# A change to a kernel

A Trainium2 kernel in Tile. Each change is traced through the code before it is run; then its result is given, and at the end why.

## The inputs

From the reference program:

~~~python
kernel_name = 'mk_macaron_d1_jaxref_r4_9d5a06'
~~~

The reference program's inputs, by name, type and shape:

~~~text
L0_attn_x: float32 [4, 1024, 256]
L0_attn_lnq_s: float32 [256]
L0_attn_lnq_b: float32 [256]
L0_attn_Wq: float32 [256, 1024]
L0_attn_bq: float32 [1024]
L0_attn_lnk_s: float32 [256]
L0_attn_lnk_b: float32 [256]
L0_attn_Wk: float32 [256, 1024]
L0_attn_bk: float32 [1024]
L0_attn_lnv_s: float32 [256]
L0_attn_lnv_b: float32 [256]
L0_attn_Wv: float32 [256, 1024]
L0_attn_bv: float32 [1024]
L0_attn_Wo: float32 [1024, 256]
L0_attn_bo: float32 [256]
L0_attn_lnm_s: float32 [256]
L0_attn_lnm_b: float32 [256]
L0_attn_W1: float32 [256, 512]
L0_attn_b1: float32 [512]
L0_attn_W2: float32 [512, 256]
L0_attn_b2: float32 [256]
L0_ffn_gate_W: float32 [256, 8]
L0_ffn_W1: float32 [8, 256, 128]
L0_ffn_b1: float32 [8, 128]
L0_ffn_W2: float32 [8, 128, 256]
L0_ffn_b2: float32 [8, 256]
L0_ffn_Ws1: float32 [256, 128]
L0_ffn_bs1: float32 [128]
L0_ffn_Ws2: float32 [128, 256]
L0_ffn_bs2: float32 [256]
L0_ffn_route_scale: float32 []
~~~

## The kernel

This version passes the check below. Parts that the changes do not touch are left out, as marked.

~~~python
import math
import concourse.bass as bass
import concourse.tile as tile
from concourse import mybir, bass_isa
from concourse.masks import make_identity
F32 = mybir.dt.float32
F16 = mybir.dt.float16
I32 = mybir.dt.int32
AF = mybir.ActivationFunctionType
ALU = mybir.AluOpType
AX = mybir.AxisListType
PSUM = bass.MemoryType.PSUM
P = 128
D = 256
S = 1024
NT = S // P
H = 16
HD = 64
NPAIR = H // 2
E = 8
HID = 128
MH = 512
EPS = 1e-5
CX = 4.0
CXA = 0.125
CQK = 2.0
AQK = CXA * CQK
CV = 256.0
AV = CXA * CV
CWO = 32.0
CW1 = 32.0
CG = 16.0
CW2 = 32.0
NOSYNC = mybir.DependencyInfo(mybir.DependencyClass.NoSync, mybir.DependencyReason.DATA)
ORDER = (8, 0, 1, 2, 3, 4, 5, 6, 7)
BC = 0
KEEP = 1
SPL = 1
OD = 4
TQ = 0
BXF = 1
BWQ = 1
QG = 'sync'
QO = 'sync'
JL = 0.3
BX = 2
AHEAD = 1
KW = 8
FILL = 0.75
JOBS = (0.35, 0.35, 0.35, 0.1)
BLD = 2
BU = 3
BGB = 3
BH = 1
BAT = 2
PR = (0, 200, 50)
XP = 1
AP_ = 1
SY = 3
OY = 0
MY = 0
GELU_C = 0.044715
PN = 1
RB = 1
BWO = 1
HACT = (1,)
BPT = 3
BPK = 4
LT = 1
LV = 3
LD = 5
NV = 2
CM = 256.0
class Job:
    def __init__(self, prep, burst, second, after=None, dep=None):
        self.prep, self.burst, self.second = prep, burst, second
        self.after, self.dep, self.done = after, dep, False
class Kernel:
    def __init__(self, tc, a, nb):
        self.tc, self.nc, self.a, self.nb = tc, tc.nc, a, nb
        self.n = 0
        self.fill, self.owed = [], 0.0
        self.jobs, self.job_owed, self.runner, self.idle = [], 0.0, self.run_jobs(), True
        self.behind = None
        self.before, self.since, self.in_gelu = {}, {}, False
        self.held, self.kept = {}, []
        self.paced = []
    def tile(self, pool, shape, dt, tag, **kw):
        self.n += 1
        return pool.tile(shape, dt, tag=tag, name=f"{tag}_{self.n}", **kw)
    def S_(self):
        return self.tile(self.psS, [P, 1024], F32, "S")[:]
    def F_(self):
        return self.tile(self.psF, [P, 512], F32, "F")
    def run(self):
        tc = self.tc
        with tc.tile_pool(name="const", bufs=1) as self.cp, \
             tc.tile_pool(name="main", bufs=1) as self.mp, \
             tc.tile_pool(name="dram", bufs=1, space=bass.MemoryType.DRAM) as self.dp, \
             tc.tile_pool(name="psS", bufs=2, space=PSUM) as self.psS, \
             tc.tile_pool(name="psA", bufs=1, space=PSUM) as self.psA, \
             tc.tile_pool(name="psF", bufs=3, space=PSUM) as self.psF:
            self.x1d = [self.tile(self.dp, [S, D], F32, f"x1d{b}") for b in range(self.nb)]
            self.gd = self.tile(self.dp, [2 * self.nb, E, S], F32, "gd")
            self.av = self.tile(self.psA, [P, 512], F32, "av")
            self.xa, self.h, self.ln1, self.unbiased = {}, {}, {}, []
            with tc.tile_pool(name="setup", bufs=3) as self.sp:
# ... lines 108 to 121 left out
            with tc.tile_pool(name="att", bufs=1) as self.ap:
# ... lines 123 to 125 left out
                self.finish_jobs(self.last)
    def push(self, rank, g):
        at = len(self.fill)
        while at and self.fill[at - 1][0] > rank:
            at -= 1
        self.fill.insert(at, (rank, g))
        return g
    def pump(self, budget, job_budget):
        self.owed += budget
        while self.owed > 0 and self.fill:
            self.step()
        self.owed = min(self.owed, 1.0)
        self.job_owed += job_budget
        while self.job_owed > 0 and not (self.idle and not self.jobs):
            self.job_step()
        self.job_owed = min(self.job_owed, 1.0)
    def step(self):
        item = self.fill[0]
        c = next(item[1], None)
        if c is None:
            self.fill.remove(item)
        else:
            self.owed -= c
    def job_step(self):
        self.job_owed -= next(self.runner)
    def run_jobs(self):
        last = None
        def prep_next():
            if self.jobs and (self.jobs[0].dep is None or self.jobs[0].dep.done):
                next(self.jobs[0].prep, None)
# ... lines 156 to 162 left out
        while True:
# ... lines 164 to 172 left out
            hp = self.tile(self.mp, [P, 2, E + 1, 512], F16, "hp", bufs=BH)
            for c in job.burst(hp):
                yield c
            yield from end()
            for t in range(4):
                for c in job.second(t, hp):
                    for _ in range(max(1, round(c * PN))):
                        prep_next()
                    yield c
            last = job
    def late(self, i, name):
        if name is not None:
            self.tc.add_manual_dep(i.ins, name, NOSYNC, reason="order")
    def tabled(self, out, in_, func, **kw):
        i = self.nc.scalar.activation(out, in_, func, **kw).ins
        gelu = func == AF.Gelu
        if gelu != self.in_gelu:
            self.before, self.since, self.in_gelu = self.since, {}, gelu
        for name in [self.since["last"]] if func != AF.Tanh and "last" in self.since else self.before.values():
            self.tc.add_manual_dep(i, name, NOSYNC, reason="table order")
        self.since[i.name if func == AF.Tanh else "last"] = i.name
    def drain(self, g=None):
        while self.fill and (g is None or any(x[1] is g for x in self.fill)):
            self.step()
    def finish_jobs(self, jobs):
        while not all(j.done for j in jobs):
            self.job_step()
    def finish(self, g):
        for _ in g:
            pass
    def split_w(self, src, scale, col, name, width):
        nc = self.nc
        C = src.shape[1]
        if name is None:
            hi = self.tile(self.sp, [P, C, width], F16, "sph", bufs=2)
            lo = self.tile(self.sp, [P, C, width], F16, "spl", bufs=2)
        else:
            hi = self.cp.tile([P, C, width], F16, tag=name + "h", name=name + "h")
            lo = self.cp.tile([P, C, width], F16, tag=name + "l", name=name + "l")
        eng = nc.gpsimd if C > 1 and width > E and SPL else nc.vector
        def go():
            for c in range(C):
                x = src[:, c, :]
                if col is None and eng is nc.vector:
                    nc.scalar.mul(hi[:, c, :], x, scale)
                    eng.scalar_tensor_tensor(lo[:, c, :], x, scale, hi[:, c, :], ALU.mult, ALU.subtract)
                else:
                    i = (eng.tensor_scalar(x, x, scale, None, ALU.mult) if col is None else
                         eng.tensor_scalar(x, x, col[:, c:c + 1], scale, ALU.mult, ALU.mult))
                    if eng is nc.vector:
                        self.late(i, self.held.get("router"))
                    nc.scalar.copy(hi[:, c, :], x)
                    eng.tensor_tensor(lo[:, c, :], x, hi[:, c, :], ALU.subtract)
                yield 0
        return hi, lo, go()
    def split_to(self, src, scale, col, dram, at):
        C, width = src.shape[1:]
        hi, lo, g = self.split_w(src, scale, col, None, width)
        yield from g
        for i, t in enumerate((hi, lo)):
            self.nc.sync.dma_start(dram[i, :, at:at + C * width].rearrange("p (c n) -> p c n", c=C), t[:])
    def split_now(self, *args):
        hi, lo, g = self.split_w(*args)
        for _ in g:
            pass
        return hi, lo
    def cols(self, ap, n, name):
        t = self.cp.tile([P, n], F32, tag=name, name=name)
        self.nc.sync.dma_start(t[:], ap.rearrange("(c p) -> p c", p=P), allow_slow_non_contiguous=True)
        return t
    def load_w(self, ap, c, width):
        t = self.tile(self.sp, [P, c, width], F32, "wload")
        self.nc.sync.dma_start(t[:], ap.rearrange("(c p) n -> p c n", p=P))
        return t
    def bias_cols(self, w, bcol, scale, base, name):
        nc = self.nc
        n = base.shape[1]
        out = self.cp.tile([P, n], F32, tag=name, name=name)
        ps = self.av[:, :P]
        for i in range(n):
            for kc in range(2):
                m = nc.tensor.matmul(ps[:, i:i + 1], w[:, kc, i * P:(i + 1) * P], bcol[:, kc:kc + 1],
                                     start=(kc == 0), stop=(kc == 1))
                if kc == 0:
                    self.late(m, self.held["gates"])
        nc.vector.tensor_tensor(out[:], ps[:, :n], base[:], ALU.add)
        nc.vector.tensor_scalar(out[:], out[:], scale, None, ALU.mult)
        return out
    def row_bcast(self, ap, n, name):
        t = self.cp.tile([P, n], F32, tag=name, name=name)
        self.nc.sync.dma_start(t[:], ap.rearrange("(o n) -> o n", o=1).broadcast_to([P, n]))
        return t
    def setup_ffn(self):
        nc, a, cp = self.nc, self.a, self.cp
        self.ident = cp.tile([P, P], F32, tag="ident", name="ident")
        make_identity(nc, self.ident[:])
        gw = self.tile(self.sp, [P, 2, E], F32, "gwl", bufs=1)
        nc.sync.dma_start(gw[:], a["gW"].rearrange("(c p) n -> p c n", p=P))
        self.rs = self.row_bcast(a["rs"], 1, "rs")
        self.mhalf = cp.tile([P, 4, 2], F32, tag="mhalf", name="mhalf")
        nc.gpsimd.memset(self.mhalf[:], -0.5)
        wf = self.tile(self.sp, [P, E + 1, 512], F32, "wf", bufs=1)
        for kc in range(2):
# ... lines 276 to 278 left out
        self.b1 = cp.tile([P, E + 1], F32, tag="b1f", name="b1f")
# ... lines 280 to 283 left out
        b2 = self.tile(self.sp, [E + 1, 1, D], F32, "b2f", bufs=1)
# ... lines 285 to 287 left out
        self.rank = cp.tile([P, E, 4], F32, tag="rank", name="rank")
        nc.gpsimd.iota(self.rank[:], [[-1, E], [0, 4]], base=E, channel_multiplier=0,
                       allow_small_or_imprecise_dtypes=True)
        self.gt3 = cp.tile([P, S], F16, tag="gt3", name="gt3")
        self.b23 = cp.tile([P, D], F16, tag="b23", name="b23")
# ... lines 293 to 296 left out
        self.sel = cp.tile([P, E, P], F16, tag="sel", name="sel")
# ... lines 298 to 302 left out
        self.wfs = cp.tile([P, E + 1, 2, 512], F16, tag="wfs", name="wfs")
# ... lines 304 to 313 left out
        b2h = self.b23[:E + 1]
        nc.scalar.mul(b2h, b2[:, 0, :], CW2)
        nc.scalar.mul(self.b23[32:32 + E + 1], b2[:, 0, :], CW2)
        nc.vector.scalar_tensor_tensor(self.b23[64:64 + E + 1], b2[:, 0, :], CW2, b2h, ALU.mult, ALU.subtract)
    def setup_attention(self):
        nc, a, cp = self.nc, self.a, self.cp
        self.mk = cp.tile([P, 2, P], F16, tag="mk", name="mk")
        nc.gpsimd.memset(self.mk[:], 0.0)
        nc.gpsimd.memset(self.mk[0:1, 0, P - 1:P], -999.0)
        nc.gpsimd.memset(self.mk[0:1, 1, 0:1], 1.0)
        self.low = []
        for n, j in enumerate((0, 0, 1)):
            t = cp.tile([P, 2, S], F16, tag=f"low{n}", name=f"low{n}")
            r = 64 - 64 * j
            nc.gpsimd.memset(t[r:r + 64], 0.0)
            if j == 0:
                nc.gpsimd.memset(t[r:r + 1, 1, :], CM)
            nc.sync.dma_start(t[r + 1:r + 2, 1, S - P:], self.mk[0:1, 0, :])
            nc.sync.dma_start(t[r + 1:r + 2, 0, 0:P], self.mk[0:1, 1, :])
            self.low.append(t)
        self.V = []
        for i in range(NV):
            t = cp.tile([P, NT, 2, 129], F16, tag=f"V{i}", name=f"V{i}")
            nc.gpsimd.memset(t[:, :, :, 64:65], 1.0)
            self.V.append(t)
        yield 0
        self.wqd = self.tile(self.dp, [NPAIR, P, 3, 2, 2, P], F16, "wqd")
        self.bqkv = []
# ... lines 342 to 355 left out
        self.wod = self.tile(self.dp, [2, P, 8 * D], F16, "wod")
        w = self.load_w(a["Wo"], 8, D)
        self.bo = self.row_bcast(a["bo"], D, "bo")
        bv = self.tile(self.sp, [P, NPAIR, P], F32, "bvb", bufs=1)
        nc.vector.tensor_copy(bv[:], self.bqkv[2][:].unsqueeze(2).to_broadcast([P, NPAIR, P]))
        ps = self.av[:, :D]
        for c in range(NPAIR):
            nc.tensor.matmul(ps, bv[:, c, :], w[:, c, :], start=(c == 0), stop=(c == NPAIR - 1))
        nc.vector.scalar_tensor_tensor(self.bo[:], ps, 1.0 / AV, self.bo[:], ALU.mult, ALU.add)
        yield from self.split_to(w, CWO, None, self.wod, 0)
        s = self.cols(a["lnm_s"], 2, "lnms")
        bc = self.cols(a["lnm_b"], 2, "lnmb")
        base = self.cols(a["b1"], 4, "b1base")
        w = self.load_w(a["W1"], 2, MH)
        self.mb1 = self.bias_cols(w, bc, 1.0, base, "mb1")
        hi, lo, g = self.split_w(w, CW1, s, "mw1", MH)
        yield from g
        self.mw1 = hi, lo
        w = self.load_w(a["W2"], 4, D)
        hi, lo, g = self.split_w(w, CW2, None, "mw2", D)
        yield from g
        self.mw2 = hi, lo
        self.mb2 = self.row_bcast(a["b2"], D, "mb2")
    def stats(self, x, mv, r, nb, twice=False):
        nc = self.nc
        for t in range(4):
            st = self.tile(self.mp, [P, 6], F32, "bst", bufs=2)
            nc.vector.bn_stats(st[:], x[:, t, :])
            nc.vector.bn_aggr(mv[:, t, :], st[:])
            if t % 2:
                yield 0
        k = 2 if twice else 1
        v = self.tile(self.mp, [P, 4, 2], F32, "var", bufs=2)[:, :, :k]
        c = 1.0 if twice else CX
        nc.gpsimd.tensor_scalar(v[:, :, 0], mv[:, :, 1], EPS, 1.0 / c ** 2, ALU.add, ALU.mult)
        if twice:
            nc.gpsimd.tensor_scalar(v[:, :, 1], mv[:, :, 1], (1.0 + EPS) / CXA ** 2, EPS ** 2 / CXA ** 2,
                                    ALU.mult, ALU.add)
        nc.gpsimd.tensor_tensor(r[:, :, :k], v, self.mhalf[:, :, :k], ALU.pow)
        nb = nb[:, :, :k]
        nc.gpsimd.tensor_tensor(nb, r[:, :, :k], mv[:, :, 0:1].to_broadcast([P, 4, k]), ALU.mult)
        nc.gpsimd.tensor_scalar(nb, nb, -1.0, 0.0, ALU.mult, ALU.add)
        yield 0
    def ln_tiles(self, name, bufs=2):
        return [self.tile(self.mp, [P, 4, 2], F32, name + n, bufs=bufs) for n in ("mv", "r", "nb")]
    def transposed(self, x, r, nb, xt, dma):
        nc = self.nc
        for g in range(0, 4, 2):
            xn = self.tile(self.mp, [P, 2, D], F32, "ld", bufs=BLD)
# ... lines 405 to 407 left out
            if dma:
                st = self.tile(self.mp, [P, 2, 2, D], F16, "xs", bufs=2)
# ... lines 410 to 424 left out
    def half_tile(self):
        return self.tile(self.mp, [P, 4, 4, P], F16, "xF", bufs=BXF)
    def mm(self, *args, start, **kw):
        i = self.nc.tensor.matmul(*args, start=start, **kw).ins
        if start and self.behind is not None:
            self.tc.add_manual_dep(i, self.behind, NOSYNC, reason="pace")
    def mm3(self, out, wh, wl, xh, xl, first=True, last=True):
        mm = self.mm
        mm(out, wh, xh, start=first, stop=False)
        mm(out, wh, xl, start=False, stop=False)
        mm(out, wl, xh, start=False, stop=last)
    def router(self, xt, slot, half, spread):
# ... lines 437 to 439 left out
        ps = self.S_() if spread else self.F_()
# ... lines 441 to 446 left out
        def psum(i, k=E):
            return scratch[:, i:i + k].rearrange("p e t -> p t e")
        def sbuf(tag, k=E):
            return self.tile(wk, [P, k, n], F32, tag)[:].rearrange("p e t -> p t e")
# ... lines 451 to 481 left out
        if not spread:
            gt = self.tile(wk, [E, 512], F32, "ld", bufs=BLD)
        ps = self.S_() if spread else self.F_()
# ... lines 485 to 494 left out
        last = nc.vector.tensor_tensor(self.gt3[32:32 + E, o], gp, self.gt3[:E, o], ALU.subtract)
        self.held.setdefault("router", last.ins.name)
        yield 0
    def ffn(self, x, slot, half, burst, after, dep=None):
# ... lines 499 to 501 left out
        def prep():
            nonlocal xt
            mv, r, nb = self.ln_tiles("f")
            yield from self.stats(x(), mv, r, nb)
            xt = self.half_tile()
            yield from self.transposed(x(), r[:, :, 0], nb[:, :, 0], xt, not spread)
            yield from self.router(xt, slot, half, spread)
        def burst(hp):
            hs = slice(half * 512, half * 512 + 512)
            for i, e in enumerate(ORDER):
                ps = self.F_()
                for kc in range(2):
                    ks = slice(kc * HID, (kc + 1) * HID)
                    self.mm3(ps[:].rearrange("p (t c) -> p t c", t=4), self.wfs[:, e, 0, ks], self.wfs[:, e, 1, ks],
                             xt[:, :, kc, :], xt[:, :, 2 + kc, :], first=(kc == 0), last=(kc == 1))
                u = self.tile(wk, [P, 512], F32, "u", bufs=BU)[:] if spread else ps[:]
                self.tabled(u, ps[:], AF.Gelu, bias=self.b1[:, e:e + 1], scale=1.0 / (CX * CW1))
                if e == E:
                    nc.scalar.mul(hp[:, 0, e], u, CG)
                    nc.vector.scalar_tensor_tensor(hp[:, 1, e], u, CG, hp[:, 0, e], ALU.mult, ALU.subtract)
                    continue
                if spread:
                    if e % 2 == 0:
                        two = self.S_()
                    gb = two[:, e % 2 * 512:e % 2 * 512 + 512]
                    nc.tensor.matmul(gb, self.sel[:, e, :], self.gt3[:, hs], start=True, stop=True)
                else:
                    gb = self.tile(wk, [P, 512], F32, "gb", bufs=BGB)[:]
                    getattr(nc, QG).dma_start(gb, self.gd[slot, e, hs].unsqueeze(0).broadcast_to([P, 512]))
                nc.vector.tensor_tensor(u, u, gb, ALU.mult)
                nc.scalar.copy(hp[:, 0, e], u)
                nc.vector.tensor_tensor(hp[:, 1, e], u, hp[:, 0, e], ALU.subtract)
            yield BC
        def second(t, hp):
            acc = self.F_()[:, :D]
            ts = slice(t * P, (t + 1) * P)
# ... lines 538 to 548 left out
    def half_of(self, a, half):
        return a[half * 512:half * 512 + 512].rearrange("(t p) d -> p t d", p=P)
    def load_x(self, b, half):
        x = self.tile(self.mp, [P, 4, D], F32, "x", bufs=BX)
        getattr(self.nc, QO).dma_start(x[:], self.half_of(self.a["x"][b], half))
        return x
    def front(self, b, xs=None):
        nc = self.nc
        self.ln1[b] = []
        xs = xs or {}
        def job(half):
            def x():
                if half not in xs:
                    xs[half] = self.load_x(b, half)
                return xs[half]
            def after():
                getattr(nc, QO).dma_start(self.half_of(self.x1d[b], half), x()[:])
                ln = self.ln_tiles("a", 6)
                self.ln1[b].append(ln)
                yield from self.stats(x(), *ln, True)
                if b == 0:
                    yield from self.front_ln(b, half, x())
            return self.ffn(x, 2 * b, half, b == 0, after=after)
        return [job(0), job(1)]
    def front_ln(self, b, half, x=None):
        nc, mp = self.nc, self.mp
        if half == 0:
            self.h[b] = self.tile(mp, [P, NT, D], F32, "h", bufs=2)
            self.xa[b] = self.tile(mp, [P, NT, 4, P], F16, "xA")
        hs = slice(half * 4, half * 4 + 4)
        h, xa = self.h[b][:, hs], self.xa[b][:, hs]
        if x is None:
            x = h
            getattr(nc, QO).dma_start(h, self.half_of(self.x1d[b], half))
        _, r, nb = self.ln1[b][half]
        yield from self.transposed(x, r[:, :, 1], nb[:, :, 1], xa, b > 0)
        for t in range(4):
            nc.gpsimd.tensor_scalar(h[:, t, :], x[:, t, :], r[:, t, 0:1], nb[:, t, 0:1], ALU.mult, ALU.add)
        self.unbiased.append(h)
        if b:
            self.add_bo()
        yield 0
    def add_bo(self):
        for h in self.unbiased:
            self.nc.gpsimd.tensor_tensor(h, h, self.bo[:].unsqueeze(1).to_broadcast([P, 4, D]), ALU.add)
        self.unbiased = []
    def project_qk(self, b, p, i):
        nc = self.nc
        xa = self.xa[b]
        if (b, p) not in self.wq:
            self.load_wq(b, p)
        w = self.wq[b, p]
        st = self.tile(self.ap, [P, 2, S], F16, "qk", bufs=3)
        self.staged[b, p, i] = st
        wh, wl, bias = w[:, i, 0], w[:, i, 1], self.bqkv[i]
        hi, lo = st[:, 0], st[:, 1]
        for g in range(2):
            o = slice(g * 512, g * 512 + 512)
            ps = self.F_()
            for kc in range(2):
                self.mm3(ps[:].rearrange("p (t c) -> p t c", t=4), wh[:, kc], wl[:, kc],
                         xa[:, g * 4:g * 4 + 4, kc, :], xa[:, g * 4:g * 4 + 4, 2 + kc, :],
                         first=(kc == 0), last=(kc == 1))
            nc.vector.tensor_scalar(hi[:, o], ps[:], bias[:, p:p + 1], None, ALU.add)
            nc.vector.scalar_tensor_tensor(lo[:, o], ps[:], bias[:, p:p + 1], hi[:, o], ALU.add, ALU.subtract)
            yield 1.3
    def load_wq(self, b, p):
        w = self.tile(self.mp, [P, 3, 2, 2, P], F16, "wq", bufs=BWQ)
        self.nc.sync.dma_start(w[:], self.wqd[p])
        self.wq[b, p] = w
    def stack(self, q, j):
        dma = self.nc.sync.dma_start
        b, p = divmod(q, NPAIR)
        sq, sk = (self.staged[b, p, i] for i in range(2))
        own, other = slice(j * 64, j * 64 + 64), slice(64 - j * 64, 128 - j * 64)
        AC = self.tile(self.ap, [P, 2, S], F16, f"AC{j}", bufs=2 - j)
        low = self.low[q % 2 if j == 0 else 2]
        dma(AC[own, 0], sq[own, 0])
        dma(AC[own, 1], sk[own, 0])
        dma(AC[other, 0], sq[own, 1])
        dma(AC[other, 1], sk[own, 0])
        dma(low[own, 0], sq[own, 0])
        dma(low[own, 1], sk[own, 1])
        self.stacks[q, j] = AC, low
    def project_v(self, b, p):
        nc = self.nc
        xa = self.xa[b]
        V = self.V[(b * NPAIR + p) % NV]
        w = self.wq.pop((b, p))
        wh, wl = w[:, 2, 0], w[:, 2, 1]
        for g in range(2):
            ps = self.F_()
            for t in range(4):
                for kc in range(2):
                    self.mm3(ps[:, t * P:(t + 1) * P], xa[:, g * 4 + t, kc, :], xa[:, g * 4 + t, 2 + kc, :], wh[:, kc], wl[:, kc],
                             first=(kc == 0), last=(kc == 1))
            src = ps[:].rearrange("p (t j d) -> p t j d", t=4, j=2)
            vs = V[:, g * 4:g * 4 + 4]
            nc.vector.tensor_copy(vs[:, :, :, 0:64], src)
            nc.vector.tensor_tensor(vs[:, :, :, 65:129], src, vs[:, :, :, 0:64], ALU.subtract)
            yield 1.4
    def att_transposed(self, b, p, att):
        nc = self.nc
        st = self.tile(self.ap, [P, 2, S], F16, "pk", bufs=BPK)
        av = att[:].rearrange("p t d -> p (t d)")
        nc.scalar.copy(st[:, 0], av)
        (nc.gpsimd if AP_ else nc.vector).tensor_tensor(st[:, 1], av, st[:, 0], ALU.subtract)
        aT = self.tile(self.ap, [P, 2, S], F16, "aT", bufs=BAT)
        nc.sync.dma_start_transpose(aT[:].rearrange("p i (t c) -> p (i t) c", c=P), st[:].rearrange("p i k -> p (i k)"))
        self.aT[b, p] = aT[:, 0], aT[:, 1]
        yield 0.3
    def maxima(self, q, t):
        nc, ap = self.nc, self.ap
        mm = nc.tensor.matmul
        AC, low = self.stacks[q, 0]
        qs = slice(t * P, (t + 1) * P)
        ps = self.S_()
        for h in range(2):
            hs = slice(h * 512, h * 512 + 512)
            mm(ps[:, hs], AC[:, 0, qs], AC[:, 1, hs], start=True, stop=(h == 0 or t > 0), skip_group_check=True)
        if t == 0:
            mm(ps[:, S - P:], self.mk[:, 1, :], self.mk[:, 0, :], start=False, stop=True, skip_group_check=True)
        if t % 4 == 0:
            self.mx = self.tile(ap, [P, 4], F32, "mx", bufs=2)
        nc.vector.tensor_reduce(self.mx[:, t % 4:t % 4 + 1], ps, AX.X, ALU.max, negate=True)
        if t % 4 == 3:
            tp = self.F_()
            nc.tensor.transpose(tp[:4, :P], self.mx[:], self.ident[:])
            row = self.tile(ap, [4, P], F16, "mrow", bufs=2)
            nc.vector.tensor_scalar(row[:], tp[:4, :P], 1.0 / CM, None, ALU.mult)
            to = low[64:65, 0, (t - 3) * P:(t + 1) * P]
            nc.sync.dma_start(to.rearrange("o (t c) -> o t c", c=P), row[:])
    def scores(self, q, j, c):
        nc, ap = self.nc, self.ap
        mm = nc.tensor.matmul
        AC, low = self.stacks[q, j]
        ps = self.S_()
        pt = self.tile(ap, [P, S], F32, "pt", bufs=BPT)
        if j == 0:
            qs = slice(c // 4 * 512, c // 4 * 512 + 512)
            for h in range(2):
                k = c % 4 * 2 + h
                ks, o = slice(k * P, (k + 1) * P), ps[:, h * 512:h * 512 + 512]
                mm(o, low[:, 1, ks], low[:, 0, qs], start=True, stop=False, skip_group_check=True)
                mi = mm(o, AC[:, 1, ks], AC[:, 0, qs], start=False, stop=True, skip_group_check=True)
            self.tabled(pt[:], ps, AF.Exp)
        else:
            qs = slice(c * P, (c + 1) * P)
            for n, (l, r) in enumerate(((low[:, 0, qs], low[:, 1]), (AC[:, 0, qs], AC[:, 1]))):
                for h in range(2):
                    hs = slice(h * 512, h * 512 + 512)
                    mi = mm(ps[:, hs], l, r[:, hs], start=(n == 0), stop=(n == 1), skip_group_check=True)
            m = self.tile(ap, [P, 1], F32, "dmx", bufs=2)
            nc.vector.tensor_reduce(m[:], ps, AX.X, ALU.max, negate=True)
            self.tabled(pt[:], ps, AF.Exp, bias=m[:])
        self.paced.append(mi.ins.name)
        self.live[q, j, c] = pt
    def turned(self, q, j, c):
        nc = self.nc
        pt = self.live[q, j, c]
        pk = self.tile(self.ap, [P, 2, S], F16, "pk", bufs=BPK)
        nc.scalar.copy(pk[:, 0], pt[:])
        nc.gpsimd.tensor_tensor(pk[:, 1], pt[:], pk[:, 0], ALU.subtract)
        if j:
            pT = self.tile(self.ap, [P, 2 * NT, P], F16, "pT", bufs=2)
            nc.sync.dma_start_transpose(pT[:], pk[:].rearrange("p i k -> p (i k)"))
            pk = pT
        self.live[q, j, c] = pk
    def values(self, q, j, c):
        nc, ap = self.nc, self.ap
        mm = nc.tensor.matmul
        pk = self.live.pop((q, j, c))
        V = self.V[q % NV]
        def add(o, hi, lo, k, first, last):
            v = V[:, k, j, :]
            mm(o[:, 0:65], hi, v[:, 0:65], start=first, stop=False, skip_group_check=True)
            mm(o[:, 0:64], hi, v[:, 65:129], start=False, stop=False, skip_group_check=True)
            mm(o[:, 0:65], lo, v[:, 0:65], start=False, stop=last, skip_group_check=True)
        if q not in self.att:
            self.att[q] = self.tile(ap, [P, NT, P], F32, "at")
        at = self.att[q]
        if j == 0:
            half, n = divmod(c, 4)
            avt = self.av[:, :260].rearrange("p (t d) -> p t d", t=4)
            for t in range(4):
                for h in range(2):
                    ps = slice(h * 512 + t * P, h * 512 + (t + 1) * P)
                    add(avt[:, t], pk[:, 0, ps], pk[:, 1, ps], n * 2 + h, n == 0 and h == 0 and t == 0,
                        n == 3 and h == 1)
            if n == 3:
                rc = self.tile(ap, [P, 4], F32, "rc", bufs=2)
                nc.vector.reciprocal(rc[:], avt[:, :, 64])
                nc.vector.tensor_tensor(at[:, half * 4:half * 4 + 4, 0:64], avt[:, :, 0:64],
                                        rc[:].unsqueeze(2).to_broadcast([P, 4, 64]), ALU.mult)
        else:
            o = self.F_()
            for k in range(NT):
                add(o, pk[:, k, :], pk[:, NT + k, :], k, k == 0, k == NT - 1)
            rc = self.tile(ap, [P, 1], F32, "rd", bufs=2)
            nc.vector.reciprocal(rc[:], o[:, 64:65])
            nc.vector.tensor_scalar(at[:, c, 64:128], o[:, 0:64], rc[:], None, ALU.mult)
    def attention(self):
        self.staged, self.stacks, self.aT, self.live, self.att, self.wq = {}, {}, {}, {}, {}, {}
        NQ = self.nb * NPAIR
        N = NQ * 16
        order = [(0, 0)] + [x for c in range(1, NT) for x in ((0, c), (1, c - 1))] + [(1, NT - 1)]
        chunk = [(q, j, c) for q in range(NQ) for j, c in order]
        fronts, backs = dict(enumerate(self.fronts)), {}
        self.owed = self.job_owed = 0.0
        later = []
        qk, pv = {}, {}
        def at(i, d):
            q, s = divmod(i + d, 16)
            return q if s == 0 and 0 <= q < NQ else None
        def ahead(i):
            q = at(i, 22)
            if q is not None:
                b, p = divmod(q, NPAIR)
                if p == 0 and b > 0:
                    self.finish_jobs(fronts[b])
                    if b - 2 in backs:
                        self.finish_jobs(backs[b - 2])
                    self.push(1, self.front_ln(b, 0))
                    self.push(1, self.front_ln(b, 1))
                qk[q] = self.push(1, self.project_qk(b, p, 0))
            q = at(i, 0)
            if q is not None:
                self.stack(q, 1)
            q = at(i, 16)
            if q is not None:
                qk[q] = self.push(1, self.project_qk(*divmod(q, NPAIR), 1))
            q = at(i, 12)
            if q is not None:
                self.drain(qk[q])
                self.stack(q, 0)
            q = at(i, 11)
            if q is not None:
                pv[q] = self.push(1, self.project_v(*divmod(q, NPAIR)))
            q = at(i, 1)
            if q is not None:
                self.drain(pv[q])
            for t in range(NT):
                q = at(i, 10 - 2 * t)
                if q is not None:
                    with self.tc.high_priority(offset=PR[1]):
                        self.maxima(q, t)
        for i in range(-22, 0):
            ahead(i)
        for k in range(2 if AHEAD else 1, min(3, self.nb)):
            self.jobs += fronts[k]
        for i in range(N + LD):
            if i < N:
                b = chunk[i][0] // NPAIR
            ahead(i)
            if 0 <= i - LT < N:
                with self.tc.high_priority(offset=PR[0]):
                    self.turned(*chunk[i - LT])
            if i < N:
                with self.tc.high_priority(offset=PR[1]):
                    self.scores(*chunk[i])
            self.behind = self.paced[max(0, min(i, N - 1) - KW)]
            self.pump(FILL, JOBS[b % len(JOBS)] if i < N - 16 else JL)
            for j, l in ((0, LV), (1, LD)):
                if 0 <= i - l < N and chunk[i - l][1] == j:
                    q, _, c = chunk[i - l]
                    with self.tc.high_priority(offset=PR[2]):
                        self.values(q, j, c)
                    if j == 1 and c == NT - 1:
                        b, p = divmod(q, NPAIR)
                        self.finish(self.att_transposed(b, p, self.att.pop(q)))
                        if p % 2:
                            later.append((i + OD, b, p))
            if later and (i >= later[0][0] or i == N + LD - 1):
                _, b, p = later.pop(0)
                self.push(2, self.outproj(b, p - 1))
                if p == NPAIR - 1:
                    backs[b] = self.back(b)
                    self.push(2, self.queue(backs[b], b))
                    if b + 3 < self.nb:
                        fronts[b + 3] = self.front(b + 3)
                        self.push(2, self.queue(fronts[b + 3]))
    def outproj(self, b, p):
        nc, mp = self.nc, self.mp
        h = self.h[b]
        w = self.tile(mp, [P, 2, 2, D], F16, "wo", bufs=BWO)
        getattr(nc, QO).dma_start(w[:], self.wod[:, :, p * D:p * D + 2 * D].rearrange("i p (c n) -> p i c n", c=2))
        aT = [self.aT.pop((b, p + c)) for c in range(2)]
        for g in range(4):
            ps = self.F_()
            for t in range(2):
                ts = slice((g * 2 + t) * P, (g * 2 + t + 1) * P)
                for c in range(2):
                    self.mm3(ps[:, t * D:(t + 1) * D], aT[c][0][:, ts], aT[c][1][:, ts], w[:, 0, c], w[:, 1, c],
                             first=(c == 0), last=(c == 1))
                if t == 0 and OY:
                    yield 0.65
            hv = h[:, g * 2:g * 2 + 2, :].rearrange("p t d -> p (t d)")
            nc.vector.scalar_tensor_tensor(hv, ps[:], 1.0 / (AV * CWO), hv, ALU.mult, ALU.add)
            yield 0.65 if OY else 1.3
    def queue(self, jobs, b=None):
        if b == self.nb - 2:
            self.kept = jobs[-KEEP:]
            jobs = jobs[:-KEEP]
        elif b == self.nb - 1 and self.kept:
            jobs = jobs[:2] + self.kept + jobs[2:]
        self.jobs += jobs
        yield 0
    def back(self, b):
        nc, mp = self.nc, self.mp
        h = self.h[b]
        burst = b == self.nb - 1
        def half_h(half):
            return lambda: h[:, half * 4:half * 4 + 4]
        def after(half):
            getattr(nc, QO).dma_start(self.half_of(self.a["out"][b], half), half_h(half)())
            yield 0
        m = [self.mlp(b, half, half_h(half)(), burst) for half in range(2)]
        self.last = [self.ffn(half_h(half), 2 * b + 1, half, burst, lambda half=half: after(half), m[half])
                     for half in range(2)]
        return m + self.last
    def mlp(self, b, half, h, burst):
        nc, mp = self.nc, self.mp
        w1h, w1l = self.mw1
        w2h, w2l = self.mw2
        xt, direct = None, burst
        def prep():
            nonlocal xt
            mv, r, nb = self.ln_tiles("f")
            yield from self.stats(h, mv, r, nb)
            xt = self.half_tile()
            yield from self.transposed(h, r[:, :, 0], nb[:, :, 0], xt, not direct)
            for g in range(0, 4, 2):
                y = self.tile(mp, [P, 2, D], F32, "ld", bufs=BLD)
                getattr(nc, QO).dma_start(y[:], self.half_of(self.x1d[b], half)[:, g:g + 2])
                hv = h[:, g:g + 2, :]
                nc.gpsimd.tensor_tensor(hv, hv, y[:], ALU.add)
                nc.gpsimd.tensor_tensor(hv, hv, self.mb2[:].unsqueeze(1).to_broadcast([P, 2, D]), ALU.add)
                yield 0
        def burst(hp):
            for c in range(4):
                cs = slice(c * P, (c + 1) * P)
                ps = self.F_()
                for kc in range(2):
                    self.mm3(ps[:].rearrange("p (t c) -> p t c", t=4), w1h[:, kc, cs], w1l[:, kc, cs],
                             xt[:, :, kc, :], xt[:, :, 2 + kc, :], first=(kc == 0), last=(kc == 1))
                v = self.tile(mp, [P, 512], F32, "u", bufs=BU)[:]
                u = ps[:]
                nc.scalar.activation(u, u, AF.Identity, bias=self.mb1[:, c:c + 1], scale=1.0 / (CX * CW1))
                nc.scalar.activation(v, u, AF.Square)
                nc.vector.scalar_tensor_tensor(v, v, 1.0 / GELU_C, u, ALU.add, ALU.mult)
                self.tabled(v, v, AF.Tanh, scale=GELU_C * math.sqrt(2.0 / math.pi))
                nc.vector.scalar_tensor_tensor(u, v, 1.0, u, ALU.add, ALU.mult)
                nc.scalar.mul(hp[:, 0, c], u, CG / 2)
                nc.vector.scalar_tensor_tensor(hp[:, 1, c], u, CG / 2, hp[:, 0, c], ALU.mult, ALU.subtract)
                yield MY
        def second(t, hp):
            acc = self.F_()[:, :D]
            ts = slice(t * P, (t + 1) * P)
            for c in range(4):
                self.mm3(acc, hp[:, 0, c, ts], hp[:, 1, c, ts], w2h[:, c, :], w2l[:, c, :],
                         first=(c == 0), last=(c == 3))
            hv = h[:, t, :]
            nc.vector.scalar_tensor_tensor(hv, acc, 1.0 / (CG * CW2), hv, ALU.mult, ALU.add)
            yield 1.3
        return Job(prep(), burst, second)
_MAP = {"x": "L0_attn_x", "gW": "L0_ffn_gate_W", "W1f": "L0_ffn_W1", "b1f": "L0_ffn_b1", "W2f": "L0_ffn_W2",
        "b2f": "L0_ffn_b2", "Ws1": "L0_ffn_Ws1", "bs1": "L0_ffn_bs1", "Ws2": "L0_ffn_Ws2", "bs2": "L0_ffn_bs2",
# ... lines 916 to 919 left out
def kernel(**inputs):
# ... lines 921 to 925 left out
    for short, name in _MAP.items():
# ... lines 927 to 930 left out
        aps[short] = nc.dram_tensor(f"in_{name}_dram", v.shape, mybir.dt.from_np(v.dtype), kind="ExternalInput").ap()
    shape = arrays["in_L0_attn_x_dram"].shape
    aps["out"] = nc.dram_tensor("out_0_dram", shape, F32, kind="ExternalOutput").ap()
# ... lines 934 to 938 left out
~~~

## The check

Each version is built for the chip and then run in the instruction-level simulator with its race detector on. The run must end, and the outputs must be finite and agree with the reference within bounds. A version can fail by a data race, a semaphore race, a deadlock, NaN or inf, wrong values, a read of memory that it has not written, or a refusal by the build. The simulator fills memory that was never written with NaN and refuses most reads of bytes that still belong to an earlier tile. Tile gives a tile its slot at its first write; tiles of one tag take their slots in the order in which the code first writes them, while other ready work may be reordered; a deadlock over slots is found when the kernel is built.

## Change 1, to the kernel above

~~~diff
--- before.py
+++ after.py
@@ -38,7 +38,7 @@
 SPL = 1
 OD = 4
 TQ = 0
-BXF = 1
+BXF = 2
 BWQ = 1
 QG = 'sync'
 QO = 'sync'
@@ -49,8 +49,8 @@
 FILL = 0.75
 JOBS = (0.35, 0.35, 0.35, 0.1)
 BLD = 2
-BU = 3
-BGB = 3
+BU = 2
+BGB = 2
 BH = 1
 BAT = 2
 PR = (0, 200, 50)
@@ -68,7 +68,9 @@
 BPK = 4
 LT = 1
 LV = 3
-LD = 5
+LD = 6
+LQ = 3
+DR = 2
 NV = 2
 CM = 256.0
 class Job:
@@ -84,7 +86,7 @@
         self.behind = None
         self.before, self.since, self.in_gelu = {}, {}, False
         self.held, self.kept = {}, []
-        self.paced = []
+        self.paced, self.queued, self.deferred, self.now = [], None, [], 0
     def tile(self, pool, shape, dt, tag, **kw):
         self.n += 1
         return pool.tile(shape, dt, tag=tag, name=f"{tag}_{self.n}", **kw)
@@ -183,6 +185,18 @@
     def late(self, i, name):
         if name is not None:
             self.tc.add_manual_dep(i.ins, name, NOSYNC, reason="order")
+    def dma(self, out, in_, turn=False):
+        start = self.nc.sync.dma_start_transpose if turn else self.nc.sync.dma_start
+        i = start(out, in_)
+        self.late(i, self.queued)
+        self.queued = i.ins.name
+    def defer(self, steps, f):
+        self.deferred.append((self.now + steps, f))
+    def due(self, i):
+        self.now = i
+        for x in [x for x in self.deferred if x[0] <= i]:
+            self.deferred.remove(x)
+            x[1]()
     def tabled(self, out, in_, func, **kw):
         i = self.nc.scalar.activation(out, in_, func, **kw).ins
         gelu = func == AF.Gelu
@@ -322,11 +336,11 @@
         nc.gpsimd.memset(self.mk[0:1, 0, P - 1:P], -999.0)
         nc.gpsimd.memset(self.mk[0:1, 1, 0:1], 1.0)
         self.low = []
-        for n, j in enumerate((0, 0, 1)):
+        for n in range(4):
             t = cp.tile([P, 2, S], F16, tag=f"low{n}", name=f"low{n}")
-            r = 64 - 64 * j
+            r = 64 - n % 2 * 64
             nc.gpsimd.memset(t[r:r + 64], 0.0)
-            if j == 0:
+            if r:
                 nc.gpsimd.memset(t[r:r + 1, 1, :], CM)
             nc.sync.dma_start(t[r + 1:r + 2, 1, S - P:], self.mk[0:1, 0, :])
             nc.sync.dma_start(t[r + 1:r + 2, 0, 0:P], self.mk[0:1, 1, :])
@@ -368,13 +382,10 @@
         base = self.cols(a["b1"], 4, "b1base")
         w = self.load_w(a["W1"], 2, MH)
         self.mb1 = self.bias_cols(w, bc, 1.0, base, "mb1")
-        hi, lo, g = self.split_w(w, CW1, s, "mw1", MH)
-        yield from g
-        self.mw1 = hi, lo
+        self.mwd = self.tile(self.dp, [2, P, 2 * 2 * MH], F16, "mwd")
+        yield from self.split_to(w, CW1, s, self.mwd, 0)
         w = self.load_w(a["W2"], 4, D)
-        hi, lo, g = self.split_w(w, CW2, None, "mw2", D)
-        yield from g
-        self.mw2 = hi, lo
+        yield from self.split_to(w, CW2, None, self.mwd, 2 * MH)
         self.mb2 = self.row_bcast(a["b2"], D, "mb2")
     def stats(self, x, mv, r, nb, twice=False):
         nc = self.nc
@@ -592,50 +603,49 @@
         for h in self.unbiased:
             self.nc.gpsimd.tensor_tensor(h, h, self.bo[:].unsqueeze(1).to_broadcast([P, 4, D]), ALU.add)
         self.unbiased = []
-    def project_qk(self, b, p, i):
+    def load_wqk(self, b, p):
+        w = self.tile(self.mp, [P, 2, 2, 2, P], F16, "wqk")
+        self.dma(w[:], self.wqd[p, :, :2])
+        self.wq[b, p, 0] = w
+    def load_wv(self, b, p):
+        w = self.tile(self.mp, [P, 2, 2, P], F16, "wv")
+        self.dma(w[:], self.wqd[p, :, 2])
+        self.wq[b, p, 1] = w
+    def project_qk(self, b, p):
         nc = self.nc
         xa = self.xa[b]
-        if (b, p) not in self.wq:
-            self.load_wq(b, p)
-        w = self.wq[b, p]
-        st = self.tile(self.ap, [P, 2, S], F16, "qk", bufs=3)
-        self.staged[b, p, i] = st
-        wh, wl, bias = w[:, i, 0], w[:, i, 1], self.bqkv[i]
-        hi, lo = st[:, 0], st[:, 1]
-        for g in range(2):
-            o = slice(g * 512, g * 512 + 512)
-            ps = self.F_()
-            for kc in range(2):
-                self.mm3(ps[:].rearrange("p (t c) -> p t c", t=4), wh[:, kc], wl[:, kc],
-                         xa[:, g * 4:g * 4 + 4, kc, :], xa[:, g * 4:g * 4 + 4, 2 + kc, :],
-                         first=(kc == 0), last=(kc == 1))
-            nc.vector.tensor_scalar(hi[:, o], ps[:], bias[:, p:p + 1], None, ALU.add)
-            nc.vector.scalar_tensor_tensor(lo[:, o], ps[:], bias[:, p:p + 1], hi[:, o], ALU.add, ALU.subtract)
-            yield 1.3
-    def load_wq(self, b, p):
-        w = self.tile(self.mp, [P, 3, 2, 2, P], F16, "wq", bufs=BWQ)
-        self.nc.sync.dma_start(w[:], self.wqd[p])
-        self.wq[b, p] = w
+        w = self.wq.pop((b, p, 0))
+        st = self.tile(self.ap, [P, 2, 2, S], F16, "qk")
+        self.staged[b, p] = st
+        for i in range(2):
+            wh, wl, bias = w[:, i, 0], w[:, i, 1], self.bqkv[i]
+            hi, lo = st[:, i, 0], st[:, i, 1]
+            for g in range(2):
+                o = slice(g * 512, g * 512 + 512)
+                ps = self.F_()
+                for kc in range(2):
+                    self.mm3(ps[:].rearrange("p (t c) -> p t c", t=4), wh[:, kc], wl[:, kc],
+                             xa[:, g * 4:g * 4 + 4, kc, :], xa[:, g * 4:g * 4 + 4, 2 + kc, :],
+                             first=(kc == 0), last=(kc == 1))
+                nc.vector.tensor_scalar(hi[:, o], ps[:], bias[:, p:p + 1], None, ALU.add)
+                nc.vector.scalar_tensor_tensor(lo[:, o], ps[:], bias[:, p:p + 1], hi[:, o], ALU.add, ALU.subtract)
+                yield 1.3
     def stack(self, q, j):
-        dma = self.nc.sync.dma_start
-        b, p = divmod(q, NPAIR)
-        sq, sk = (self.staged[b, p, i] for i in range(2))
+        st = self.staged[divmod(q, NPAIR)]
         own, other = slice(j * 64, j * 64 + 64), slice(64 - j * 64, 128 - j * 64)
-        AC = self.tile(self.ap, [P, 2, S], F16, f"AC{j}", bufs=2 - j)
-        low = self.low[q % 2 if j == 0 else 2]
-        dma(AC[own, 0], sq[own, 0])
-        dma(AC[own, 1], sk[own, 0])
-        dma(AC[other, 0], sq[own, 1])
-        dma(AC[other, 1], sk[own, 0])
-        dma(low[own, 0], sq[own, 0])
-        dma(low[own, 1], sk[own, 1])
+        AC = self.tile(self.ap, [P, 2, S], F16, f"AC{j}", bufs=2)
+        low = self.low[q % 2 * 2 + j]
+        parts = st[own].rearrange("p i l s -> p (i l) s")
+        self.dma(AC[own], st[own, :, 0])
+        self.dma(AC[other], parts[:, 1:3])
+        self.dma(low[own], parts[:, 0:4:3])
         self.stacks[q, j] = AC, low
     def project_v(self, b, p):
         nc = self.nc
         xa = self.xa[b]
         V = self.V[(b * NPAIR + p) % NV]
-        w = self.wq.pop((b, p))
-        wh, wl = w[:, 2, 0], w[:, 2, 1]
+        w = self.wq.pop((b, p, 1))
+        wh, wl = w[:, 0], w[:, 1]
         for g in range(2):
             ps = self.F_()
             for t in range(4):
@@ -653,10 +663,14 @@
         av = att[:].rearrange("p t d -> p (t d)")
         nc.scalar.copy(st[:, 0], av)
         (nc.gpsimd if AP_ else nc.vector).tensor_tensor(st[:, 1], av, st[:, 0], ALU.subtract)
-        aT = self.tile(self.ap, [P, 2, S], F16, "aT", bufs=BAT)
-        nc.sync.dma_start_transpose(aT[:].rearrange("p i (t c) -> p (i t) c", c=P), st[:].rearrange("p i k -> p (i k)"))
-        self.aT[b, p] = aT[:, 0], aT[:, 1]
-        yield 0.3
+        def turn():
+            g = self.outs.get((b, p - 2 - p % 2) if p > 1 else (b - 1, NPAIR - 2))
+            if g is not None:
+                self.drain(g)
+            aT = self.tile(self.ap, [P, 2, S], F16, "aT", bufs=BAT)
+            self.dma(aT[:].rearrange("p i (t c) -> p (i t) c", c=P), st[:].rearrange("p i k -> p (i k)"), True)
+            self.aT[b, p] = aT[:, 0], aT[:, 1]
+        self.defer(DR, turn)
     def maxima(self, q, t):
         nc, ap = self.nc, self.ap
         mm = nc.tensor.matmul
@@ -677,7 +691,7 @@
             row = self.tile(ap, [4, P], F16, "mrow", bufs=2)
             nc.vector.tensor_scalar(row[:], tp[:4, :P], 1.0 / CM, None, ALU.mult)
             to = low[64:65, 0, (t - 3) * P:(t + 1) * P]
-            nc.sync.dma_start(to.rearrange("o (t c) -> o t c", c=P), row[:])
+            self.defer(DR, lambda: self.dma(to.rearrange("o (t c) -> o t c", c=P), row[:]))
     def scores(self, q, j, c):
         nc, ap = self.nc, self.ap
         mm = nc.tensor.matmul
@@ -709,11 +723,11 @@
         pk = self.tile(self.ap, [P, 2, S], F16, "pk", bufs=BPK)
         nc.scalar.copy(pk[:, 0], pt[:])
         nc.gpsimd.tensor_tensor(pk[:, 1], pt[:], pk[:, 0], ALU.subtract)
-        if j:
-            pT = self.tile(self.ap, [P, 2 * NT, P], F16, "pT", bufs=2)
-            nc.sync.dma_start_transpose(pT[:], pk[:].rearrange("p i k -> p (i k)"))
-            pk = pT
         self.live[q, j, c] = pk
+    def turn(self, q, j, c):
+        pT = self.tile(self.ap, [P, 2 * NT, P], F16, "pT", bufs=3)
+        self.dma(pT[:], self.live[q, j, c][:].rearrange("p i k -> p (i k)"), True)
+        self.live[q, j, c] = pT
     def values(self, q, j, c):
         nc, ap = self.nc, self.ap
         mm = nc.tensor.matmul
@@ -748,7 +762,7 @@
             nc.vector.reciprocal(rc[:], o[:, 64:65])
             nc.vector.tensor_scalar(at[:, c, 64:128], o[:, 0:64], rc[:], None, ALU.mult)
     def attention(self):
-        self.staged, self.stacks, self.aT, self.live, self.att, self.wq = {}, {}, {}, {}, {}, {}
+        self.staged, self.stacks, self.aT, self.live, self.att, self.wq, self.wo, self.outs = {}, {}, {}, {}, {}, {}, {}, {}
         NQ = self.nb * NPAIR
         N = NQ * 16
         order = [(0, 0)] + [x for c in range(1, NT) for x in ((0, c), (1, c - 1))] + [(1, NT - 1)]
@@ -761,7 +775,11 @@
             q, s = divmod(i + d, 16)
             return q if s == 0 and 0 <= q < NQ else None
         def ahead(i):
-            q = at(i, 22)
+            self.due(i)
+            q = at(i, 27)
+            if q is not None:
+                self.load_wqk(*divmod(q, NPAIR))
+            q = at(i, 24)
             if q is not None:
                 b, p = divmod(q, NPAIR)
                 if p == 0 and b > 0:
@@ -770,29 +788,27 @@
                         self.finish_jobs(backs[b - 2])
                     self.push(1, self.front_ln(b, 0))
                     self.push(1, self.front_ln(b, 1))
-                qk[q] = self.push(1, self.project_qk(b, p, 0))
-            q = at(i, 0)
-            if q is not None:
-                self.stack(q, 1)
+                qk[q] = self.push(1, self.project_qk(b, p))
             q = at(i, 16)
             if q is not None:
-                qk[q] = self.push(1, self.project_qk(*divmod(q, NPAIR), 1))
-            q = at(i, 12)
+                self.drain(qk[q])
+            q = at(i, 14)
             if q is not None:
-                self.drain(qk[q])
-                self.stack(q, 0)
-            q = at(i, 11)
+                for j in range(2):
+                    self.stack(q, j)
+                self.load_wv(*divmod(q, NPAIR))
+            q = at(i, 10)
             if q is not None:
                 pv[q] = self.push(1, self.project_v(*divmod(q, NPAIR)))
             q = at(i, 1)
             if q is not None:
                 self.drain(pv[q])
             for t in range(NT):
-                q = at(i, 10 - 2 * t)
+                q = at(i, 12 - 2 * t)
                 if q is not None:
                     with self.tc.high_priority(offset=PR[1]):
                         self.maxima(q, t)
-        for i in range(-22, 0):
+        for i in range(-27, 0):
             ahead(i)
         for k in range(2 if AHEAD else 1, min(3, self.nb)):
             self.jobs += fronts[k]
@@ -806,6 +822,9 @@
             if i < N:
                 with self.tc.high_priority(offset=PR[1]):
                     self.scores(*chunk[i])
+            if 0 <= i - LQ < N and chunk[i - LQ][1]:
+                with self.tc.high_priority(offset=PR[0]):
+                    self.turn(*chunk[i - LQ])
             self.behind = self.paced[max(0, min(i, N - 1) - KW)]
             self.pump(FILL, JOBS[b % len(JOBS)] if i < N - 16 else JL)
             for j, l in ((0, LV), (1, LD)):
@@ -815,23 +834,30 @@
                         self.values(q, j, c)
                     if j == 1 and c == NT - 1:
                         b, p = divmod(q, NPAIR)
-                        self.finish(self.att_transposed(b, p, self.att.pop(q)))
+                        self.att_transposed(b, p, self.att.pop(q))
+                        if p % 2:
+                            self.load_wo(b, p - 1)
                         if p % 2:
                             later.append((i + OD, b, p))
+            if i == N + LD - 1:
+                self.due(i + DR)
             if later and (i >= later[0][0] or i == N + LD - 1):
                 _, b, p = later.pop(0)
-                self.push(2, self.outproj(b, p - 1))
+                self.outs[b, p - 1] = self.push(2, self.outproj(b, p - 1))
                 if p == NPAIR - 1:
                     backs[b] = self.back(b)
                     self.push(2, self.queue(backs[b], b))
                     if b + 3 < self.nb:
                         fronts[b + 3] = self.front(b + 3)
                         self.push(2, self.queue(fronts[b + 3]))
+    def load_wo(self, b, p):
+        w = self.tile(self.mp, [P, 2, 2, D], F16, "wo", bufs=BWO)
+        self.dma(w[:], self.wod[:, :, p * D:p * D + 2 * D].rearrange("i p (c n) -> p i c n", c=2))
+        self.wo[b, p] = w
     def outproj(self, b, p):
         nc, mp = self.nc, self.mp
         h = self.h[b]
-        w = self.tile(mp, [P, 2, 2, D], F16, "wo", bufs=BWO)
-        getattr(nc, QO).dma_start(w[:], self.wod[:, :, p * D:p * D + 2 * D].rearrange("i p (c n) -> p i c n", c=2))
+        w = self.wo.pop((b, p))
         aT = [self.aT.pop((b, p + c)) for c in range(2)]
         for g in range(4):
             ps = self.F_()
@@ -857,6 +883,12 @@
         nc, mp = self.nc, self.mp
         h = self.h[b]
         burst = b == self.nb - 1
+        if burst:
+            self.mw = []
+            for i in range(2):
+                t = self.tile(self.ap, [P, 2 * NT, P], F16, "pT", bufs=3)[:].rearrange("p (l c) n -> p l (c n)", l=2)
+                self.dma(t, self.mwd[:, :, i * 2 * MH:(i + 1) * 2 * MH].rearrange("l p n -> p l n"))
+                self.mw.append(t)
         def half_h(half):
             return lambda: h[:, half * 4:half * 4 + 4]
         def after(half):
@@ -868,8 +900,7 @@
         return m + self.last
     def mlp(self, b, half, h, burst):
         nc, mp = self.nc, self.mp
-        w1h, w1l = self.mw1
-        w2h, w2l = self.mw2
+        w1, w2 = None, None
         xt, direct = None, burst
         def prep():
             nonlocal xt
@@ -885,11 +916,20 @@
                 nc.gpsimd.tensor_tensor(hv, hv, self.mb2[:].unsqueeze(1).to_broadcast([P, 2, D]), ALU.add)
                 yield 0
         def burst(hp):
+            nonlocal w1, w2
+            if direct:
+                w1, w2 = self.mw
+            else:
+                w = hp[:, :, 4:8].rearrange("p l c n -> p l (c n)")
+                nc.sync.dma_start(w, self.mwd[:].rearrange("l p n -> p l n"))
+                w1, w2 = w[:, :, :2 * MH], w[:, :, 2 * MH:]
+            w1 = w1.rearrange("p l (c n) -> p l c n", c=2)
+            w2 = w2.rearrange("p l (c n) -> p l c n", c=4)
             for c in range(4):
                 cs = slice(c * P, (c + 1) * P)
                 ps = self.F_()
                 for kc in range(2):
-                    self.mm3(ps[:].rearrange("p (t c) -> p t c", t=4), w1h[:, kc, cs], w1l[:, kc, cs],
+                    self.mm3(ps[:].rearrange("p (t c) -> p t c", t=4), w1[:, 0, kc, cs], w1[:, 1, kc, cs],
                              xt[:, :, kc, :], xt[:, :, 2 + kc, :], first=(kc == 0), last=(kc == 1))
                 v = self.tile(mp, [P, 512], F32, "u", bufs=BU)[:]
                 u = ps[:]
@@ -905,7 +945,7 @@
             acc = self.F_()[:, :D]
             ts = slice(t * P, (t + 1) * P)
             for c in range(4):
-                self.mm3(acc, hp[:, 0, c, ts], hp[:, 1, c, ts], w2h[:, c, :], w2l[:, c, :],
+                self.mm3(acc, hp[:, 0, c, ts], hp[:, 1, c, ts], w2[:, 0, c, :], w2[:, 1, c, :],
                          first=(c == 0), last=(c == 3))
             hv = h[:, t, :]
             nc.vector.scalar_tensor_tensor(hv, acc, 1.0 / (CG * CW2), hv, ALU.mult, ALU.add)
~~~

### Trace

1. The diff in order.
 - Constants: `BXF` 1→2, `BU` and `BGB` 3→2, `LD` 5→6, new `LQ = 3`, `DR = 2`.
 - New helpers `dma`, `defer`, `due`. `dma` links each start to the previous one with a NOSYNC edge.
 - Setup: four `low` tensors instead of three. `mw1`/`mw2` leave SBUF for the DRAM tile `mwd`.
 - Projections: tag `wq` becomes `wqk` and `wv`. `qk` becomes one tile [P,2,2,S].
 - `stack`: three DMAs instead of six, `AC1` bufs 2, `low[q % 2 * 2 + j]`.
 - `att_transposed` and `maxima` defer their DMAs. `turn` is split from `turned`, with `pT` bufs 3.
 - Schedule offsets move to 27, 24, 16, 14, 10, 1 and 12-2t.
 - `wo` is loaded early, and `outs` records the outproj generators.
 - `mlp` takes its weights from `self.mw` (tag `pT`) or from `hp[:, :, 4:8]`.

2. Space, per partition. xF +4 KiB, `u` and `gb` -2 KiB each, `low` +4, mw tensors -8, `wq` split 0, `qk` 12→8 so -4, `AC1` +4, `pT` +4. The sum is 0. Growth is nil, so no further sum is needed.

3. Does the new layout of `stack` give the same bytes? `st` dims are (i,l), so `parts` is q-hi, q-lo, k-hi, k-lo. `AC[own]` gets `st[own, :, 0]` = q-hi, k-hi. `AC[other]` gets `parts[:, 1:3]` = q-lo, k-hi. `low[own]` gets `parts[:, 0:4:3]` = entries 0 and 3 = q-hi, k-lo. These match the six removed lines. Partitions are taken from dim 0 on both sides, as the Trainium skill's DMA page requires.

4. Are the `low` constants right for each j? `r = 64 - n % 2 * 64` gives 64,0,64,0. Index `q % 2 * 2 + j` is even for j=0, so r=64: rows 64.. hold zeros, CM in row 64 and the mask in row 65. For j=1, r=0, and own is 64:128. No own-half write touches them.

5. Can `stack` overwrite `low` or `AC` while q-2 is still to be read in the code? `stack(q)` runs at 16q-14. The last `scores(q-2)` is at 16(q-2)+15 = 16q-17. Reads are traced first, and two AC slots per j suffice.

6. Deferred row maxima. `maxima` t=3 runs at 16q-12+6 = 16q-6, and its DMA at 16q-4. The first reader, `scores` j=0 c=0, is at 16q. For t=7 the maxima is at 16q+2 and the DMA at 16q+4. Chunk (0,4) has index 7, so it reads the second half at 16q+7. The lambda closes over its own call's `to` and `row`. `due(i)` runs at the head of `ahead(i)`, before scores. Each write precedes its reader.

7. Single-slot tags, where a reader traced after the next first write could deadlock.
 - `wqk`: load at 16q-27, projection pushed at 16q-24, drained at 16q-16, next load at 16q-11.
 - `qk`: drained at 16q-16, read by `stack` at 16q-14, next allocated at 16q-8 at the earliest.
 - `wv`: load at 16q-14, drained at 16q-1, next load at 16q+2.
 - For q=0 the steps -27, -24, -16, -14, -10, -1 all lie in `range(-27, 0)`.
 All readers come before the next write in the code.

8. V with NV=2. The last `values(q-2)` is at 16(q-2)+15+6 = 16q-11. `project_v(q)` is pushed at 16q-10, so it cannot write earlier. For xA, `project_v(8b-1)` is pushed at 128b-26 and `front_ln(b)` at 128b-24, both rank 1, and `push` places equal ranks after. The old xA is read first.

9. `pT` with three slots. The j=1 indices are 2,4,…,14,15. `turn` is at index+3 and `values` at the end of index+6. At step 18 `turn(15)` needs the slot of index 10, whose values ran at step 16; 12 and 14 hold the others. At step 21, index 18 of the running count needs 12's slot, read at step 18. The middle and the end of a round both fit.

10. `pk` with four slots. Chunk c is written at c+1 and read by c+3 (`turn` or j=0 `values`), while its slot returns at c+5 or, with the attention tile between, c+4. The attention tile is written at step i and read by the deferred transpose in `due(i+2)`, after only one `turned`. Its slot is asked for again at i+4. No reader lies behind its successor.

11. `aT` (2 slots) and `wo` (1). Turn p=2 first drains `outs[b,0]`, pushed 4 steps after p=1's end while the turn comes 18 after. p=3 maps to 3-2-1 = 0 as well. Turns 0 and 1 of the next batch name (b-1,6). `load_wo` for p=3 follows 16 steps after the end of p=2, whose turn at +2 already drained the old outproj. `outproj` starts at +4, after both its transposes at +2. At the last step `load_wo`, then `due(i + DR)`, then `push` keeps that order. `due` is called from outside any running generator, so `drain` inside it does not re-enter one.

12. Could the NOSYNC chain make a cycle? Each edge goes from a later traced DMA to an earlier one, all on sync. Steps 7 to 11 show every slot waited for is released by earlier code, so no wait in the chain points forward. The edge is only issue order. The Trainium skill's DMA page says DMAs through one engine are not ordered in completion, but data dependences here stay with tile tracking.

13. MLP weights. `mwd` is [2,P,2048]; W1 fills 0:1024 (2×512) and W2 1024:2048 (4×256). `hp[:, :, 4:8]` is 4×512 = 2048 per l, while MLP results use 0..3. `w2` is nonlocal, set in `burst` and read in `second` with the same `hp`. In the last batch, two `pT` tiles of 16×128 = 2048 view as [P,2,1024], after the last `values`. `self.mw` is set in `back` before those jobs exist. The bytes are written before each read.

14. Left out in part: `end`, `ffn`, `kernel`, `router`, `run`, `run_jobs`, `second`, `setup_attention`, `setup_ffn`, `transposed`. Printed uses of the removed names `mw1`, `mw2`, `load_wq` are all replaced. Crossbar transposes go through `nc.sync` in the printed lines; the Trainium skill's warning concerns two different streams.

15. Weighing: no fault was found. The riskiest new access is the deferred transpose reading `pk` into `aT` after its slot might be wanted. It is closed by `self.drain(g)` in `turn` and by `DR = 2` against four `pk` slots. The remaining doubt is the builder's treatment of the chain and unseen lines. The forecast is that the version passes.

Verdict before the run: it passes the check (chance of passing: 85 in 100).

### Result

The version passed the check. It also gave the right result on a Trainium2 chip.

## Why change 1 passed

A near version deadlocked:

~~~text
DeadlockException: Deadlock detected!
Tile aT_661_4676 (needed by I-4677, InstDmaTransposeAnt from kernel.py::190) is waiting for a slot of tag 'aT' of pool 'att' (bufs=2); all of that tag's slots are held by aT_388_2734, aT_536_3740.
Tile gb_735_5185 (needed by I-5186, InstDMACopy from kernel.py::541) is waiting for a slot of tag 'gb' of pool 'main' (bufs=2); all of that tag's slots are held by gb_731_5159, gb_733_5172.
Tile pk_685_4829 (needed by I-4830, InstTensorCopy from kernel.py::721) is waiting for a slot of tag 'pk' of pool 'att' (bufs=4); all of that tag's slots are held by pk_647_4552, pk_654_4606, pk_662_4678, pk_678_4809.
[cut]
~~~

From that version to this one:

~~~diff
--- before.py
+++ after.py
@@ -665,4 +665,7 @@
         (nc.gpsimd if AP_ else nc.vector).tensor_tensor(st[:, 1], av, st[:, 0], ALU.subtract)
         def turn():
+            g = self.outs.get((b, p - 2 - p % 2) if p > 1 else (b - 1, NPAIR - 2))
+            if g is not None:
+                self.drain(g)
             aT = self.tile(self.ap, [P, 2, S], F16, "aT", bufs=BAT)
             self.dma(aT[:].rearrange("p i (t c) -> p (i t) c", c=P), st[:].rearrange("p i k -> p (i k)"), True)
@@ -760,5 +763,5 @@
             nc.vector.tensor_scalar(at[:, c, 64:128], o[:, 0:64], rc[:], None, ALU.mult)
     def attention(self):
-        self.staged, self.stacks, self.aT, self.live, self.att, self.wq, self.wo = {}, {}, {}, {}, {}, {}, {}
+        self.staged, self.stacks, self.aT, self.live, self.att, self.wq, self.wo, self.outs = {}, {}, {}, {}, {}, {}, {}, {}
         NQ = self.nb * NPAIR
         N = NQ * 16
@@ -841,5 +844,5 @@
             if later and (i >= later[0][0] or i == N + LD - 1):
                 _, b, p = later.pop(0)
-                self.push(2, self.outproj(b, p - 1))
+                self.outs[b, p - 1] = self.push(2, self.outproj(b, p - 1))
                 if p == NPAIR - 1:
                     backs[b] = self.back(b)
~~~

The easiest place to break is the ring of two `aT` slots. `outproj` reads them, and it is a generator that `pump` advances only as budget allows, while `turn` runs at a fixed step through `defer(DR, turn)`. The near version differs only in recording `self.outs` and in the `self.drain(g)` block. Its build stopped with `aT_661_4676` waiting while `aT_388_2734` and `aT_536_3740` held both slots. The added drain does nothing to a finished generator, so the repair shows that their `outproj` had not been traced to its end. A slot is then wanted before its remaining readers stand in the code. The waiting `pk_685_4829` shows the jam reaching the exponent path: one of its holders is `pk_654_4606`, likely the `st` that the blocked transpose must read, since `st` is made two steps before `aT_661_4676`. The `gb` wait is likely a consequence.

Here `turn` looks up the previous pair's generator and drains it before creating `aT`. For p = 2 and 3 the key is (b, 0), and for p = 0 and 1 it is (b-1, 6). All matmuls reading the old slots therefore precede the new first write. At the end, `self.due(i + DR)` comes before the last `outproj` is pushed, so its `aT` entries exist. The deciding rule comes from the text of the check and the message: a tile takes its slot at first write, in code order per tag, while other ready work may be reordered, and a slot cycle is found at build; here the NOSYNC chain of `self.dma` likely closes the cycle, since it keeps the later sync DMAs behind the waiting transpose.

The trace in hindsight. The forecast was right. Step 11 decided it: it names the drained key for each p, and the order `load_wo`, `due`, push at the last step.

Step 11: "after both its transposes at +2" is false. Counted from the odd head pair's end, the even pair's transpose is at -14 and only the odd one's at +2; both still precede +4.

Step 12: "Steps 7 to 11 show every slot waited for is released by earlier code" is false. `AC0` and `AC1` are in step 5, and `mrow` is checked nowhere: its tiles come at 16q-6, 16q+2 and 16q+10, with the first read traced at 16q-4, so two slots suffice.

The pass settles step 15's doubt about the chain and the unseen lines of step 14 for this build and this run.

To carry over. When a tile's write stands at a fixed step in a chain of ordered DMAs while its readers sit in a budget-driven generator, check that the generator holding the old slots' readers is drained before the new tile's first write.
